# A change to a kernel

A Trainium2 kernel in Tile for eight cores. Each change is traced through the code before it is run; then its result is given, and at the end why.

## The inputs

From the reference program:

~~~python
kernel_name = 'mk_seq_preln_d1_jaxref_r8_d16aee'
_drawn_inputs = setup_float32
def setup_float32(seed: int=0):
    np.random.seed(seed)
    _w = jnp.asarray
    def _L0_attn_setup():
        import jax, jax.numpy as jnp
        import numpy as np
        LN_EPS = 1e-05
        def _phi(x):
            return jax.nn.elu(x) + 1.0
        key = jax.random.key(0)
        ks = jax.random.split(key, 5)
        B, N, D = (4, 1024, 128)
        s = 1.0 / np.sqrt(D)
        return {'H': jax.random.normal(ks[0], (B, N, D), dtype=jnp.float32), 'W_qkv': jax.random.normal(ks[1], (3 * D, D), dtype=jnp.float32) * s, 'b_qkv': jax.random.normal(ks[2], (3 * D,), dtype=jnp.float32) * 0.01, 'W_proj': jax.random.normal(ks[3], (D, D), dtype=jnp.float32) * s, 'b_proj': jax.random.normal(ks[4], (D,), dtype=jnp.float32) * 0.01, 'gamma': jnp.ones((D,), dtype=jnp.float32), 'beta': jnp.zeros((D,), dtype=jnp.float32)}
    _L0_attn_in = _L0_attn_setup()
    def _L0_ffn_setup():
        import jax, jax.numpy as jnp
        import numpy as np
        D_MODEL = 128
        HIDDEN = 512
        N_EXPERTS = 8
        TOP_K = 2
        key = jax.random.key(0)
        k_x, k_r, k_w1, k_w2 = jax.random.split(key, 4)
        x = jax.random.normal(k_x, (2, 128, D_MODEL), dtype=jnp.float32)
        Wr = jax.random.normal(k_r, (D_MODEL, N_EXPERTS), dtype=jnp.float32) * 0.02
        W1 = jax.random.normal(k_w1, (N_EXPERTS, D_MODEL, HIDDEN), dtype=jnp.float32) * 0.02
        W2 = jax.random.normal(k_w2, (N_EXPERTS, HIDDEN, D_MODEL), dtype=jnp.float32) * 0.02
        return {'x': x, 'Wr': Wr, 'W1': W1, 'W2': W2}
    _L0_ffn_in = _L0_ffn_setup()
    _d = {'L0_attn_H': _L0_attn_in['H'], 'L0_attn_W_qkv': _L0_attn_in['W_qkv'], 'L0_attn_b_qkv': _L0_attn_in['b_qkv'], 'L0_attn_W_proj': _L0_attn_in['W_proj'], 'L0_attn_b_proj': _L0_attn_in['b_proj'], 'L0_attn_gamma': _L0_attn_in['gamma'], 'L0_attn_beta': _L0_attn_in['beta'], 'L0_ffn_Wr': _L0_ffn_in['Wr'], 'L0_ffn_W1': _L0_ffn_in['W1'], 'L0_ffn_W2': _L0_ffn_in['W2']}
    _x0 = _d['L0_attn_H']
    _d['L0_attn_H'] = jax.random.normal(jax.random.fold_in(jax.random.key(0), 1), (16, 256, 128), dtype=_x0.dtype)
    del _x0
    return _d
def setup_float32(seed=0):
    import zlib
    import numpy as np
    out = dict(_drawn_inputs(seed))
    spreads = {'L0_attn_gamma': (1.0, 0.2), 'L0_attn_beta': (0.0, 0.1)}
    factors = {'L0_ffn_Wr': 4.756, 'L0_ffn_W1': 4.547, 'L0_ffn_W2': 4.492}
    for name, (base, spread) in spreads.items():
        noise = np.random.default_rng([zlib.crc32(name.encode()), seed]).standard_normal(out[name].shape)
        drawn = base * np.exp(spread * noise) if base else spread * noise
        out[name] = jnp.asarray(drawn.astype(out[name].dtype))
    for name, factor in factors.items():
        out[name] = (out[name] * factor).astype(out[name].dtype)
    return out
def setup_inputs():
    return {k: jnp.asarray(v).astype(jnp.bfloat16) for k, v in setup_float32(0).items()}
~~~

## The kernel

This version passes the check below.

~~~python
import numpy as np
import ml_dtypes
import concourse.tile as tile
import concourse.bass as bass
from concourse import mybir
BF = mybir.dt.bfloat16
F32 = mybir.dt.float32
F16 = mybir.dt.float16
I32 = mybir.dt.int32
ALU = mybir.AluOpType
ACT = mybir.ActivationFunctionType
AX = mybir.AxisListType
ET = mybir.EngineType
GROUP = [list(range(8))]
NS = 960
BIG = 12582912.0
def input_shard_spec():
    return {"L0_attn_H": (("core_a", "core_b", "hbm"), None, None)}
def _consts():
    p = np.arange(128)
    ident = np.eye(128)
    cen = ident - 1.0 / 128
    ltri = p[:, None] < p[None, :]
    h_row = p // 8
    h_col = (p // 8 % 4) * 4 + p // 32
    m = h_row[:, None] == h_col[None]
    e = np.arange(8)
    ehx = np.tile(np.concatenate([np.tile(e / 2.0, 4), -0.25 * np.ones(8)])[None], (128, 1))
    cb = np.concatenate([ident, cen, m, ltri, ehx], 1).astype(ml_dtypes.bfloat16)
    sel = np.zeros((128, 2, 2, 128))
    for t2 in range(2):
        for q in range(128):
            sel[q, t2, q % 2, q // 64 * 64 + t2 * 32 + q % 64 // 2] = 1
    sel = sel.reshape(128, 512).astype(ml_dtypes.bfloat16)
    mha = (p // 8 % 4)[:, None] == np.arange(4)[None]
    slot = p[:, None] + 128 * np.arange(8)[None]
    k = np.arange(7)
    row = np.concatenate([
        64 + 64 * e,
        [0], np.full(8, -BIG - 1),
        (k[:, None] + 6 - e[None]).ravel(),
    ])
    cf = np.concatenate([mha, slot, np.tile(row[None], (128, 1))], 1).astype(np.float32)
    return cb, sel, cf
def kernel(tc, ins, outs):
    nc = tc.nc
    H, Wqkv, bqkv = ins["L0_attn_H"], ins["L0_attn_W_qkv"], ins["L0_attn_b_qkv"]
    Wp, bp = ins["L0_attn_W_proj"], ins["L0_attn_b_proj"]
    gamma, beta = ins["L0_attn_gamma"], ins["L0_attn_beta"]
    Wr, W1, W2 = ins["L0_ffn_Wr"], ins["L0_ffn_W1"], ins["L0_ffn_W2"]
    out = outs[0]
    V, S, G, PE = nc.vector, nc.scalar, nc.gpsimd, nc.tensor
    cb_np, sel_np, cf_np = _consts()
    cbd = nc.inline_tensor(cb_np, name="cbd")
    seld = nc.inline_tensor(sel_np, name="seld")
    cfd = nc.inline_tensor(cf_np, name="cfd")
    with (
        tc.sbuf_pool(name="sb", bufs=1) as sb,
        tc.manual_schedule(engines={ET.PE, ET.SP, ET.Activation, ET.DVE, ET.Pool}),
    ):
        def T(shape, dt, name):
            return sb.tile(shape, dt, name=name)
        S.preload_act_table_set("natural_log_exp_and_others")
        h_sb = T([128, 4, 128], BF, "h_sb")
        for t in range(4):
            nc.sync.dma_start(out=h_sb[:, t], in_=H[:, t * 64:t * 64 + 64, :])
        cb = T([128, 552], BF, "cb")
        G.dma_start(out=cb[:], in_=cbd[:, :])
        wq_sb = T([128, 3, 128], BF, "wq_sb")
        G.dma_start(out=wq_sb[:], in_=Wqkv[:, :].rearrange("(s p) c -> p s c", p=128))
        wp_sb = T([128, 128], BF, "wp_sb")
        nc.sync.dma_start(out=wp_sb[:], in_=Wp[:, :])
        wr_sb = T([128, 8], BF, "wr_sb")
        nc.sync.dma_start(out=wr_sb[:], in_=Wr[:, :])
        ga_c = T([128, 1], BF, "ga_c")
        nc.sync.dma_start(out=ga_c[:], in_=gamma[:, None])
        cf = T([128, 85], F32, "cf")
        nc.sync.dma_start(out=cf[:], in_=cfd[:, :])
        be_b = T([128, 128], BF, "be_b")
        nc.sync.dma_start(out=be_b[:], in_=beta[None, :].to_broadcast([128, 128]))
        bp_c = T([128, 1], BF, "bp_c")
        nc.sync.dma_start(out=bp_c[:], in_=bp[:, None])
        be_c = T([128, 1], BF, "be_c")
        nc.sync.dma_start(out=be_c[:], in_=beta[:, None])
        wall = T([128, 2, 8, 512], BF, "wall")
        wo = T([128, 7, 2, 512], BF, "wo")
        sel = T([128, 2, 2, 128], BF, "sel")
        for e in range(8):
            nc.sync.dma_start(out=wall[:, 0, e], in_=W1[e])
        nc.sync.dma_start(out=sel[:], in_=seld[:, :].rearrange("p (a b c) -> p a b c", a=2, b=2))
        for e in range(8):
            nc.sync.dma_start(out=wall[:, 1, e].rearrange("p (c d) -> p c d", c=4), in_=W2[e].rearrange("(c p) d -> p c d", p=128))
        bqz = T([128, 384], BF, "bqz")
        V.memset(bqz[:], 0.0)
        zw = T([128, 512], BF, "zw")
        V.memset(zw[:], 0.0)
        V.memset(bqz[0:2, 0:256], 1.0)
        onesq = T([128, 128], BF, "onesq")
        V.memset(onesq[:], 1.0)
        ones16 = T([128, 128], F16, "ones16")
        V.memset(ones16[:], 1.0)
        vx = T([128, 4, 132], BF, "vx")
        V.memset(vx[:, :, 128:132], 1.0)
        lg = T([128, 4, 9], F32, "lg")
        V.memset(lg[:], -3e38)
        rst = T([128, 4, 9], F32, "rst")
        V.memset(rst[:], 0.0)
        V.memset(rst[:, :, 0:1], -3e38)
        eps = T([128, 1], F32, "eps")
        V.memset(eps[:], 1e-5)
        mone = T([128, 1], F32, "mone")
        V.memset(mone[:], -1.0)
        mo = T([128, 9], F32, "mo")
        V.memset(mo[:], 7.0)
        xg = T([128, 1024], BF, "xg")
        ysl = T([128, 8, 128], BF, "ysl")
        V.memset(ysl[64:128, 7], 0.0)
        G.dma_start(out=bqz[0:1, 256:384].rearrange("o (hb ha v) -> o hb ha v", hb=4, ha=4),
                    in_=bqkv[256:384].rearrange("(ha hb v) -> hb ha v", hb=4, ha=4)[None])
        G.dma_start(out=bqz[0:1, 0:256], in_=bqkv[None, 0:256])
        ioi = T([128, NS], I32, "ioi")
        G.iota(ioi[:], pattern=[[1, NS]], base=0, channel_multiplier=0)
        iof = T([128, NS], F16, "iof")
        G.tensor_copy(iof[:], ioi[:])
        ident, cen, mask, ltri, ehx = cb[:, 0:128], cb[:, 128:256], cb[:, 256:384], cb[:, 384:512], cb[:, 512:552]
        mha, slot = cf[:, 0:4], cf[:, 4:12]
        thr8, soff, k56 = cf[:, 12:20], cf[:, 20:29], cf[:, 29:85].rearrange("p (k e) -> p k e", k=7)
        with tc.psum_pool(name="ps", bufs=1) as ps:
            wm = ps.tile([128, 512], F32, name="wm", tag="b1")
            def warm(n, cols=256):
                for _ in range(n):
                    PE.matmul(wm[:, 0:cols], lhsT=zw[:, 0:128], rhs=zw[:, 0:cols], start=True, stop=True)
            warm(13)
            HT_ps = ps.tile([128, 512], BF, name="HT_ps", tag="b2")
            for t in range(4):
                PE.transpose(HT_ps[:, t * 128:(t + 1) * 128], h_sb[:, t], ident)
            wT_ps = ps.tile([128, 384], BF, name="wT_ps", tag="b0")
            for s in range(3):
                PE.transpose(wT_ps[:, s * 128:(s + 1) * 128], wq_sb[:, s], ident)
            k_ps = [ps.tile([128, 2, 128], F32, name=f"k_ps{i}", tag=f"b{6 + i}") for i in range(2)]
            for i in range(2):
                PE.matmul(k_ps[i][:], lhsT=onesq[:], rhs=bqz[:, 128:256].unsqueeze(1).to_broadcast([128, 2, 128]), start=True, stop=False)
            wc_ps = ps.tile([128, 8], F32, name="wc_ps", tag="b3")
            PE.matmul(wc_ps[:], lhsT=cen, rhs=wr_sb[:], start=True, stop=True)
            st1 = T([128, 4, 6], F32, "st1")
            mv1 = T([128, 4, 2], F32, "mv1")
            r1 = T([128, 4], F32, "r1")
            xn = T([128, 4, 128], BF, "xn")
            for i in range(2):
                sl = slice(2 * i, 2 * i + 2)
                for t in (2 * i, 2 * i + 1):
                    V.bn_stats(st1[:, t], h_sb[:, t])
                for t in (2 * i, 2 * i + 1):
                    V.bn_aggr(mv1[:, t], st1[:, t])
                S.activation(r1[:, sl], mv1[:, sl, 1], ACT.Ln, bias=eps[:])
                S.activation(r1[:, sl], r1[:, sl], ACT.Exp, scale=-0.5)
            for t in range(4):
                V.tensor_scalar(xn[:, t], h_sb[:, t], mv1[:, t, 0:1], r1[:, t:t + 1], op0=ALU.subtract, op1=ALU.mult)
            HT = T([128, 512], BF, "HT")
            wT = T([128, 384], BF, "wT")
            S.copy(wT[:, 0:256], wT_ps[:, 0:256])
            S.copy(
                wT[:, 256:384].rearrange("p (hb ha v) -> p ha hb v", hb=4, ha=4),
                wT_ps[:, 256:384].rearrange("p (ha hb v) -> p ha hb v", hb=4, ha=4),
            )
            wrc = T([128, 8], F32, "wrc")
            S.copy(wrc[:], wc_ps[:])
            wpz = T([128, 4, 128], BF, "wpz")
            wpv = wp_sb[:].rearrange("e (it ig i2 v) -> e it i2 ig v", it=2, ig=4, i2=2)
            for k in range(4):
                G.tensor_copy(wpz[:, k].rearrange("p (a b c) -> p a b c", a=4, b=4), wpv[:, k // 2, k % 2].unsqueeze(2).to_broadcast([128, 4, 4, 8]))
            gaf = T([128, 1], F32, "gaf")
            G.tensor_copy(gaf[:], ga_c[:])
            gm9 = T([128, 9], F32, "gm9")
            G.tensor_scalar(gm9[:, 8:9], gaf[:], 1.0 / 128, None, op0=ALU.mult)
            G.tensor_scalar(gm9[:, 0:8], wrc[:], gaf[:], None, op0=ALU.mult)
            gmb = T([128, 137], BF, "gmb")
            G.tensor_copy(gmb[:, 128:137], gm9[:])
            gml = T([128, 9], BF, "gml")
            G.tensor_tensor(gml[:], gm9[:], gmb[:, 128:137], op=ALU.subtract)
            wrh = T([128, 8], BF, "wrh")
            G.tensor_copy(wrh[:], wrc[:])
            wrl = T([128, 8], BF, "wrl")
            G.tensor_tensor(wrl[:], wrc[:], wrh[:], op=ALU.subtract)
            q1 = T([128, 4], F32, "q1")
            G.tensor_scalar(q1[:], r1[:], 1.0, None, op0=ALU.add)
            xT_ps = [ps.tile([128, 256], BF, name=f"xT_ps{i}", tag=f"b{5 - i}") for i in range(2)]
            xT = T([128, 512], BF, "xT")
            wz1_ps = ps.tile([128, 4, 128], F32, name="wz1_ps", tag="b0")
            wzb = T([128, 2, 4, 128], BF, "wzb")
            for t in range(2):
                PE.transpose(xT_ps[0][:, t * 128:(t + 1) * 128], xn[:, t], ident)
            S.copy(xT[:, 0:256], xT_ps[0][:])
            for k in range(4):
                PE.matmul(wz1_ps[:, k], lhsT=wpz[:, k], rhs=cen, start=True, stop=True)
            for t in range(2):
                PE.transpose(xT_ps[1][:, t * 128:(t + 1) * 128], xn[:, 2 + t], ident)
            V.tensor_copy(xT[:, 256:512], xT_ps[1][:])
            V.tensor_copy(HT[:], HT_ps[:])
            S.copy(wzb[:, 0], wz1_ps[:])
            V.tensor_scalar(gmb[:, 0:128], cen, gaf[:], None, op0=ALU.mult)
            ek = T([128, 4, 128], BF, "ek")
            kk = T([128, 4, 128], BF, "kk")
            v_ps = ps.tile([128, 4, 128], F32, name="v_ps", tag="b2")
            PE.matmul(v_ps[:], lhsT=onesq[:], rhs=bqz[:, 256:384].unsqueeze(1).to_broadcast([128, 4, 128]), start=True, stop=False)
            for t in range(4):
                PE.matmul(k_ps[t // 2][:, t % 2], lhsT=xT[:, t * 128:(t + 1) * 128], rhs=wT[:, 128:256], start=False, stop=t % 2 == 1)
            for t in range(4):
                PE.matmul(v_ps[:, t], lhsT=xT[:, t * 128:(t + 1) * 128], rhs=wT[:, 256:384], start=False, stop=t == 3)
            q_ps = ps.tile([128, 512], F32, name="q_ps", tag="b0")
            PE.matmul(q_ps[:], lhsT=bqz[:, 0:128], rhs=onesq[:].unsqueeze(1).to_broadcast([128, 4, 128]), start=True, stop=False)
            xv = xT[:].rearrange("p (t b r i) -> p b i t r", t=4, b=2, r=4)
            for b in range(2):
                PE.matmul(q_ps[:, b * 256:(b + 1) * 256], lhsT=wT[:, 0:128], rhs=xv[:, b], start=False, stop=b == 1)
            R_ps = ps.tile([128, 137], F32, name="R_ps", tag="b3")
            PE.matmul(R_ps[:], lhsT=cen, rhs=gmb[:], start=True, stop=False)
            PE.matmul(R_ps[:, 128:137], lhsT=cen, rhs=gml[:], start=False, stop=True)
            Rb = T([128, 137], BF, "Rb")
            Rl = T([128, 9], BF, "Rl")
            for i in range(2):
                sl = slice(2 * i, 2 * i + 2)
                S.activation(ek[:, sl], k_ps[i][:], ACT.Exp, bias=mone[:])
                V.scalar_tensor_tensor(kk[:, sl], k_ps[i][:], 1.0, ek[:, sl], op0=ALU.max, op1=ALU.min)
            eqq = T([128, 512], BF, "eqq")
            S.activation(eqq[:], q_ps[:], ACT.Exp, bias=mone[:])
            S.copy(vx[:, :, 0:128], v_ps[:])
            S.copy(Rb[:], R_ps[:])
            g_ps = [ps.tile([128, 132], F32, name=f"g_ps{b}", tag=f"b{5 - b}") for b in range(2)]
            for t in range(4):
                for b in range(2):
                    PE.matmul(g_ps[b][:, 128:129], lhsT=kk[b * 64:(b + 1) * 64, t], rhs=vx[b * 64:(b + 1) * 64, t, 128:129], start=t == 0, stop=t == 3)
            qT = T([128, 512], BF, "qT")
            V.scalar_tensor_tensor(qT[:], q_ps[:], 1.0, eqq[:], op0=ALU.max, op1=ALU.min)
            kden = T([128, 2, 128], BF, "kden")
            kvbd = T([128, 2, 128], BF, "kvbd")
            for b in range(2):
                V.tensor_scalar(kden[:, b], mask, g_ps[b][:, 128:129], None, op0=ALU.mult)
            for t in range(4):
                for b in range(2):
                    PE.matmul(g_ps[b][:, 0:128], lhsT=kk[b * 64:(b + 1) * 64, t], rhs=vx[b * 64:(b + 1) * 64, t, 0:128], start=t == 0, stop=t == 3)
            V.tensor_tensor(Rl[:], R_ps[:, 128:137], Rb[:, 128:137], op=ALU.subtract)
            for b in range(2):
                V.tensor_tensor(kvbd[:, b], g_ps[b][:, 0:128], mask, op=ALU.mult)
            wz1 = T([128, 4, 4, 128], BF, "wz1")
            wz2 = T([128, 4, 4, 128], BF, "wz2")
            wz3 = T([128, 4, 2, 4, 9], BF, "wz3")
            def masked(eng, dst, src, ha):
                eng.tensor_scalar(dst[:, ha], src, mha[:, ha:ha + 1], None, op0=ALU.mult)
            bsum = T([128, 1], F32, "bsum")
            V.tensor_reduce(bsum[:], be_b[:], axis=AX.X, op=ALU.add)
            D_ps = ps.tile([128, 2, 2, 2, 4, 16], F32, name="D_ps", tag="b6")
            U_ps = ps.tile([128, 2, 2, 2, 4, 16], F32, name="U_ps", tag="b7")
            qv = qT[:].rearrange("p (b it ig i2 j) -> p b ig it i2 j", b=2, it=2, ig=4, i2=2)
            def heads(dst, w_):
                for b in range(2):
                    for hb in range(4):
                        for ig in range(4):
                            PE.matmul(dst[ig * 32:ig * 32 + 32, :, :, b, hb, :], lhsT=w_[:, b, hb * 32:hb * 32 + 32], rhs=qv[:, b, ig],
                                      start=True, stop=True)
            wz2_ps = ps.tile([128, 4, 128], F32, name="wz2_ps", tag="b3")
            for k in range(4):
                PE.matmul(wz2_ps[:, k], lhsT=wpz[:, k], rhs=Rb[:, 0:128], start=True, stop=True)
            S.copy(wzb[:, 1], wz2_ps[:])
            heads(D_ps, kden)
            heads(U_ps, kvbd)
            for ha in range(4):
                masked(V, wz1, wzb[:, 0], ha)
            mix = ps.tile([128, 76], F32, name="mix", tag="b3")
            wz3_ps, lb_ps = mix[:, 0:36].rearrange("p (k c) -> p k c", k=4), mix[:, 36:76].rearrange("p (k c) -> p k c", k=5)
            for k in range(4):
                PE.matmul(wz3_ps[:, k], lhsT=wpz[:, k], rhs=Rb[:, 128:137], start=True, stop=False)
                PE.matmul(wz3_ps[:, k], lhsT=wpz[:, k], rhs=Rl[:], start=False, stop=True)
            for t in range(4):
                for n, r in enumerate((wrh, wrl)):
                    PE.matmul(lb_ps[:, t], lhsT=HT[:, t * 128:(t + 1) * 128], rhs=r[:], start=n == 0, stop=n == 1)
            for n, r in enumerate((wrh, wrl)):
                PE.matmul(lb_ps[:, 4], lhsT=be_c[:].to_broadcast([128, 128]), rhs=r[:], start=n == 0, stop=n == 1)
            wz3b = T([128, 2, 4, 9], BF, "wz3b")
            V.tensor_copy(wz3b[:, 0], wz3_ps)
            V.tensor_tensor(wz3b[:, 1], wz3_ps, wz3b[:, 0], op=ALU.subtract)
            rinv = T([128, 2, 256], F32, "rinv")
            oT = T([128, 4, 128], BF, "oT")
            Dh = D_ps[:].rearrange("p it i2 b hb j -> p it (i2 b hb j)")
            Uh = U_ps[:].rearrange("p it i2 b hb j -> p it (i2 b hb j)")
            for it in range(2):
                S.activation(rinv[:, it], Dh[:, it], ACT.Ln)
            for it in range(2):
                S.activation(rinv[:, it], rinv[:, it], ACT.Exp, scale=-1.0)
            for it in range(2):
                V.scalar_tensor_tensor(oT[:, 2 * it:2 * it + 2].rearrange("p a b -> p (a b)"), rinv[:, it], 1e6, Uh[:, it], op0=ALU.min, op1=ALU.mult)
            for ha in range(4):
                masked(V, wz3, wz3b[:], ha)
            for ha in (0, 1):
                masked(V, wz2, wzb[:, 1], ha)
            for ha in (2, 3):
                S.activation(wz2[:, ha], wzb[:, 1], ACT.Copy, scale=mha[:, ha:ha + 1])
            lgb = T([128, 4, 8], F32, "lgb")
            V.tensor_tensor(lgb[:], lb_ps[:, 0:4], q1[:].unsqueeze(2).to_broadcast([128, 4, 8]), op=ALU.mult)
            V.tensor_tensor(lgb[:], lgb[:], lb_ps[:, 4].unsqueeze(1).to_broadcast([128, 4, 8]), op=ALU.add)
            base = T([128, 4, 128], F32, "base")
            for t in range(4):
                G.tensor_scalar(base[:, t], h_sb[:, t], mv1[:, t, 0:1], q1[:, t:t + 1], op0=ALU.subtract, op1=ALU.mult)
            bmean = T([128, 1], F32, "bmean")
            G.tensor_scalar(bmean[:], bsum[:], 1.0 / 128, None, op0=ALU.mult)
            bcen = T([128, 128], F32, "bcen")
            G.tensor_scalar(bcen[:], be_b[:], bmean[:], None, op0=ALU.subtract)
            G.tensor_tensor(base[:], base[:], bcen[:].unsqueeze(1).to_broadcast([128, 4, 128]), op=ALU.add)
            mub = T([128, 4], F32, "mub")
            G.tensor_scalar(mub[:], mv1[:, :, 0], bmean[:], None, op0=ALU.add)
            P1 = [ps.tile([128, 2, 128], F32, name=f"P1{i}", tag=f"b{4 * i}") for i in range(2)]
            P3 = ps.tile([128, 4, 9], F32, name="P3", tag="b2")
            P2 = ps.tile([128, 4, 128], F32, name="P2", tag="b5")
            bpl = bp_c[:].to_broadcast([128, 128])
            for dst, r, n in ((P1[0], cen, 2), (P1[1], cen, 2), (P2, Rb[:, 0:128], 4)):
                PE.matmul(dst[:], lhsT=bpl, rhs=r.unsqueeze(1).to_broadcast([128, n, 128]), start=True, stop=False)
            for n, r in enumerate((Rb[:, 128:137], Rl[:])):
                PE.matmul(P3[:], lhsT=bpl, rhs=r.unsqueeze(1).to_broadcast([128, 4, 9]), start=n == 0, stop=False)
            for ks, hs in (((0, 1), (2, 3, 0, 1)), ((2, 3), (2, 3)), ((2, 3), (0, 1))):
                for k in ks:
                    for ha in hs:
                        PE.matmul(P1[ha // 2][:, ha % 2], lhsT=oT[:, k], rhs=wz1[:, ha, k], start=False, stop=k == 3 and ha % 2 == 1)
            for hl in range(2):
                for k in range(4):
                    for ha in range(4):
                        PE.matmul(P3[:, ha], lhsT=oT[:, k], rhs=wz3[:, ha, hl, k], start=False, stop=hl == 1 and k == 3 and ha == 3)
            for ha in range(4):
                for k in range(4):
                    PE.matmul(P2[:, ha], lhsT=oT[:, k], rhs=wz2[:, ha, k], start=False, stop=k == 3 and ha == 3)
            ss2 = T([128, 4], F32, "ss2")
            st2 = T([128, 2, 6], F32, "st2")
            mv2 = T([128, 2, 2], F32, "mv2")
            junk = T([128, 4, 128], BF, "junk")
            for t in range(2):
                S.activation(junk[:, t], P1[0][:, t], ACT.Square, accum_out=ss2[:, t:t + 1])
            for t in range(2):
                V.bn_stats(st2[:, t], P1[1][:, t])
            for t in range(2):
                V.bn_aggr(mv2[:, t], st2[:, t])
            r2 = T([128, 4], F32, "r2")
            S.activation(r2[:, 0:2], ss2[:, 0:2], ACT.Ln, bias=eps[:], scale=1.0 / 128)
            S.activation(r2[:, 2:4], mv2[:, :, 1], ACT.Ln, bias=eps[:])
            S.activation(r2[:], r2[:], ACT.Exp, scale=-0.5)
            lgv = lg[:, :, 1:9]
            V.tensor_tensor(lgv, P3[:, :, 0:8], r2[:].unsqueeze(2).to_broadcast([128, 4, 8]), op=ALU.mult)
            V.tensor_tensor(lgv, lgv, lgb[:], op=ALU.add)
            seen = T([128, 4, 9], F32, "seen")
            V.tensor_tensor_scan(seen[:].rearrange("p a b -> p (a b)"), rst[:].rearrange("p a b -> p (a b)"), lg[:].rearrange("p a b -> p (a b)"), 0.0, op0=ALU.add, op1=ALU.max)
            m1 = seen[:, :, 8]
            eq = T([128, 4, 9], F32, "eq")
            V.tensor_tensor(eq[:], seen[:], m1.unsqueeze(2).to_broadcast([128, 4, 9]), op=ALU.is_equal)
            oh = T([128, 4, 8], BF, "oh")
            V.tensor_tensor(oh[:], eq[:, :, 1:9], eq[:, :, 0:8], op=ALU.subtract)
            mu = T([128, 4], F32, "mu")
            V.tensor_tensor(mu[:], P3[:, :, 8], r2[:], op=ALU.mult)
            t1 = T([128, 4, 128], F32, "t1")
            xs = T([128, 4, 128], F32, "xs")
            ss3 = T([128, 4], F32, "ss3")
            for t in range(4):
                S.activation(t1[:, t], P2[:, t], ACT.Copy, scale=r2[:, t:t + 1])
                G.tensor_tensor(xs[:, t], t1[:, t], base[:, t], op=ALU.add)
            for t in range(4):
                S.activation(junk[:, t], xs[:, t], ACT.Square, accum_out=ss3[:, t:t + 1])
            r3 = T([128, 4], F32, "r3")
            S.activation(r3[:], ss3[:], ACT.Ln, bias=eps[:], scale=1.0 / 128)
            S.activation(r3[:], r3[:], ACT.Exp, scale=-0.5)
            xc = T([128, 4, 128], BF, "xc")
            G.tensor_copy(xc[:], xs[:])
            S.preload_act_table_set("gelu_and_others")
        with tc.psum_pool(name="fps", bufs=1, reuse_waits="tile") as fp:
            rk = fp.tile([128, 5, 8], F32, name="rk", tag="rk")
            PE.matmul(rk[:].rearrange("p a b -> p (a b)"), lhsT=onesq[:], rhs=ehx, start=True, stop=False)
            for u in range(4):
                PE.matmul(rk[:, u + 1:5], lhsT=onesq[:], rhs=oh[:, u].unsqueeze(1).to_broadcast([128, 4 - u, 8]), start=False, stop=False)
            PE.matmul(rk[:, 0:4], lhsT=ltri, rhs=oh[:], start=False, stop=True)
            V.tensor_scalar(mo[:, 1:9], rk[:, 4], 0.9985 / 64, BIG, op0=ALU.mult, op1=ALU.add)
            ge = T([128, 4, 8], F32, "ge")
            V.tensor_tensor(ge[:], rk[:, 0:4], thr8.unsqueeze(1).to_broadcast([128, 4, 8]), op=ALU.is_ge)
            cum = T([128, 9], F32, "cum")
            V.tensor_tensor_scan(cum[:], soff, mo[:], 0.0, op0=ALU.add, op1=ALU.add)
            V.tensor_tensor(ge[:], ge[:], oh[:], op=ALU.mult)
            ro = T([128, 4, 16], F32, "ro")
            V.tensor_tensor(ro[:, :, 0:8], rk[:, 0:4], oh[:], op=ALU.mult)
            V.scalar_tensor_tensor(ro[:, :, 8:16], cum[:, 0:8].unsqueeze(1).to_broadcast([128, 4, 8]), 64.0, ge[:], op0=ALU.mult, op1=ALU.mult)
            pos = T([128, 4], F32, "pos")
            V.tensor_reduce(pos[:], ro[:], axis=AX.X, op=ALU.add)
            le = T([128, 7, 8], F32, "le")
            V.tensor_tensor(le[:], cum[:, 1:9].unsqueeze(1).to_broadcast([128, 7, 8]), k56, op=ALU.is_le)
            eoff = T([128, 7], F32, "eoff")
            V.tensor_reduce(eoff[:], le[:], axis=AX.X, op=ALU.add)
            eoi = T([128, 7], I32, "eoi")
            V.tensor_scalar(eoi[:], eoff[:], 7.0, None, op0=ALU.min)
            for k in range(7):
                reg = nc.sync.value_load(eoi[0:1, k:k + 1], min_val=0, max_val=7)
                nc.sync.dma_start(out=wo[:, k].unsqueeze(2), in_=wall[:, :, bass.ds(reg, 1)])
            P_ = [T([128, NS], BF, f"P{t}") for t in range(4)]
            xg_ps = [fp.tile([128, 512], F32, name=f"xg_ps{i}", tag=f"x{i}") for i in range(2)]
            half = (slice(0, 512), slice(512, NS))
            dg = T([128, 4, 128], F16, "dg")
            for i in range(2):
                n = half[i].stop - half[i].start
                for t in range(4):
                    V.tensor_scalar(P_[t][:, half[i]], iof[:, half[i]], pos[:, t:t + 1], r3[:, t:t + 1], op0=ALU.is_equal, op1=ALU.mult)
                    PE.matmul(xg_ps[i][:, 0:n], lhsT=xc[:, t], rhs=P_[t][:, half[i]], start=t == 0, stop=t == 3)
                S.copy(xg[:, half[i]], xg_ps[i][:, 0:n])
                if i == 0:
                    for t in range(4):
                        V.tensor_scalar(dg[:, t], ident, pos[:, t:t + 1], None, op0=ALU.mult)
            lg2 = T([128, 4, 8], F32, "lg2")
            V.scalar_tensor_tensor(lg2[:], oh[:], -1e30, lgv, op0=ALU.mult, op1=ALU.add)
            m2 = T([128, 4], F32, "m2")
            V.tensor_reduce(m2[:], lg2[:], axis=AX.X, op=ALU.max)
            z = T([128, 4], F32, "z")
            V.tensor_tensor(z[:], m1, m2[:], op=ALU.subtract)
            V.tensor_tensor(z[:], z[:], r3[:], op=ALU.mult)
            S.activation(z[:], z[:], ACT.Tanh, scale=0.5)
            zb = T([128, 4], BF, "zb")
            pr_ps = fp.tile([128, 2, 2, 2, 64], F32, name="pr_ps", tag="pr")
            prow = T([128, 512], F16, "prow")
            PT = [T([128, 512], BF, f"PT{s}") for s in range(8)]
            xz = T([128, 4, 128], BF, "xz")
            def w(layer, tl, c):
                return wall[:, layer, tl, c * 128:c * 128 + 128] if tl < 8 else wo[:, tl - 8, layer, c * 128:c * 128 + 128]
            h_ps, hT = {}, {}
            def layer1(pr):
                n = 2 if pr < 7 else 1
                h_ps[pr] = fp.tile([128, 4, 128], F32, name=f"h_ps{pr}", tag="h", bufs=2)
                hT[pr] = T([128, 4, 128], BF, f"hT{pr}")
                for q in range(n):
                    for c in range(4):
                        PE.matmul(h_ps[pr][:, c, q * 64:q * 64 + 64], lhsT=w(0, 2 * pr + q, c), rhs=xg[:, pr * 128 + q * 64:pr * 128 + q * 64 + 64], start=True, stop=True)
                S.activation(hT[pr][:, :, 0:64 * n], h_ps[pr][:, :, 0:64 * n], ACT.Gelu)
            def layer2(pr0):
                for pr in (pr0, pr0 + 1):
                    n = 2 if pr < 7 else 1
                    for c in range(4):
                        for q in range(n):
                            PE.matmul(y_ps[q * 64:q * 64 + 64, pr % 4], lhsT=hT[pr][:, c, q * 64:q * 64 + 64], rhs=w(1, 2 * pr + q, c), start=c == 0, stop=c == 3)
                if pr0 < 6:
                    V.tensor_copy(ysl[:, pr0:pr0 + 2], y_ps[:, pr0 % 4:pr0 % 4 + 2])
                else:
                    V.tensor_copy(ysl[:, 6], y_ps[:, 2])
                    V.tensor_copy(ysl[0:64, 7], y_ps[0:64, 3])
            def perm(pr):
                V.tensor_scalar(PT[pr][:], prow[:], slot[:, pr:pr + 1], None, op0=ALU.is_equal)
            def unsort(pr):
                for a in range(2):
                    for s in range(2):
                        PE.matmul(out_ps[2 * a + s][:], lhsT=PT[pr][:, a * 256 + s:a * 256 + 256:2], rhs=ysl[:, pr], start=pr == 0, stop=pr == 7)
            G.tensor_tensor(mu[:], mu[:], mub[:], op=ALU.add)
            for t in range(4):
                G.tensor_scalar(xz[:, t], xs[:, t], mu[:, t:t + 1], None, op0=ALU.add)
            for t in range(4):
                PE.matmul(pr_ps[:, t // 2, :, t % 2, :], lhsT=ones16[:], rhs=dg[:, t], start=True, stop=True)
            S.copy(prow[:], pr_ps[:].rearrange("p a b t r -> p (a b t r)"))
            V.tensor_scalar(zb[:], z[:], 0.5, 0.5, op0=ALU.mult, op1=ALU.add)
            layer1(0)
            layer1(1)
            zp_ps = fp.tile([128, 4], F32, name="zp_ps", tag="y0")
            X_ps = fp.tile([128, 4, 128], F32, name="X_ps", tag="x1")
            zp = T([128, 4], F32, "zp")
            X = T([128, 4, 128], F32, "X")
            y_ps = fp.tile([128, 4, 128], F32, name="y_ps", tag="x0")
            perm(0)
            perm(1)
            layer2(0)
            layer1(2)
            layer1(3)
            perm(2)
            perm(3)
            for k in range(4):
                a, s = divmod(k, 2)
                for t2 in range(2):
                    PE.matmul(zp_ps[:, k:k + 1], lhsT=sel[:, t2, s], rhs=zb[:, 2 * a + t2:2 * a + t2 + 1], start=t2 == 0, stop=t2 == 1)
            V.tensor_copy(zp[:], zp_ps[:])
            out_ps = [fp.tile([128, 128], F32, name=f"out_ps{t}", tag=g) for t, g in enumerate(("rk", "pr", "sp", "y0"))]
            layer2(2)
            layer1(4)
            layer1(5)
            perm(4)
            perm(5)
            unsort(0)
            unsort(1)
            layer2(4)
            layer1(6)
            layer1(7)
            perm(6)
            perm(7)
            for k in range(4):
                a, s = divmod(k, 2)
                for t2 in range(2):
                    PE.matmul(X_ps[:, k], lhsT=sel[:, t2, s], rhs=xz[:, 2 * a + t2], start=t2 == 0, stop=t2 == 1)
            S.copy(X[:], X_ps[:])
            unsort(2)
            unsort(3)
            layer2(6)
            for pr in range(4, 8):
                unsort(pr)
            res = [T([128, 2, 128], BF, f"res{a}") for a in range(2)]
            every = [T([128, 8, 256], BF, f"every{a}") for a in range(2)]
            for k in range(4):
                V.scalar_tensor_tensor(res[k // 2][:, k % 2], out_ps[k][:], zp[:, k:k + 1], X[:, k], op0=ALU.mult, op1=ALU.add)
            with tc.collective(replica_groups=GROUP, shared_outs=[e[:] for e in every], sems=2) as cc:
                for a in range(2):
                    inc = cc.remote_dma_broadcast_einops(every[a][:], res[a][:].rearrange("p s d -> p (s d)"), remote_sem=cc.sems[a], repeat="R p f -> S p R f")
                    cc.wait_inc(cc.sems[a], inc, acquire=[every[a][:]])
            ov = out.rearrange("(r b) (a y s) d -> a b y r (s d)", r=8, b=2, a=2, s=2)
            for a in range(2):
                for b, eng in ((0, nc.sync), (1, nc.scalar)):
                    eng.dma_start(out=ov[a, b], in_=every[a][b * 64:(b + 1) * 64])
~~~

## The check

Each version is built for the chip and then run in the instruction-level simulator with its race detector on. The run must end, and the outputs must be finite and agree with the reference within bounds. A version can fail by a data race, a semaphore race, a deadlock, NaN or inf, wrong values, a read of memory that it has not written, or a refusal by the build. The simulator fills memory that was never written with NaN and refuses most reads of bytes that still belong to an earlier tile. Tile gives a tile its slot at its first write; tiles of one tag take their slots in the order in which the code first writes them, while other ready work may be reordered; a deadlock over slots is found when the kernel is built.

## Change 1, to the kernel above

~~~diff
--- before.py
+++ after.py
@@ -62,12 +62,12 @@
             return sb.tile(shape, dt, name=name)
         S.preload_act_table_set("natural_log_exp_and_others")
         h_sb = T([128, 4, 128], BF, "h_sb")
-        for t in range(4):
-            nc.sync.dma_start(out=h_sb[:, t], in_=H[:, t * 64:t * 64 + 64, :])
+        for b in range(2):
+            nc.sync.dma_start(out=h_sb[b * 64:(b + 1) * 64], in_=H[b].rearrange("(t r) d -> r t d", t=4))
         cb = T([128, 552], BF, "cb")
-        G.dma_start(out=cb[:], in_=cbd[:, :])
+        nc.sync.dma_start(out=cb[:], in_=cbd[:, :])
         wq_sb = T([128, 3, 128], BF, "wq_sb")
-        G.dma_start(out=wq_sb[:], in_=Wqkv[:, :].rearrange("(s p) c -> p s c", p=128))
+        nc.sync.dma_start(out=wq_sb[:], in_=Wqkv[:, :].rearrange("(s p) c -> p s c", p=128))
         wp_sb = T([128, 128], BF, "wp_sb")
         nc.sync.dma_start(out=wp_sb[:], in_=Wp[:, :])
         wr_sb = T([128, 8], BF, "wr_sb")
@@ -126,8 +126,8 @@
         mha, slot = cf[:, 0:4], cf[:, 4:12]
         thr8, soff, k56 = cf[:, 12:20], cf[:, 20:29], cf[:, 29:85].rearrange("p (k e) -> p k e", k=7)
         with tc.psum_pool(name="ps", bufs=1) as ps:
-            wm = ps.tile([128, 512], F32, name="wm", tag="b1")
             def warm(n, cols=256):
+                wm = ps.tile([128, 512], F32, name=f"wm{nc.next_id()}", tag="b1")
                 for _ in range(n):
                     PE.matmul(wm[:, 0:cols], lhsT=zw[:, 0:128], rhs=zw[:, 0:cols], start=True, stop=True)
             warm(13)
@@ -154,9 +154,9 @@
                     V.bn_aggr(mv1[:, t], st1[:, t])
                 S.activation(r1[:, sl], mv1[:, sl, 1], ACT.Ln, bias=eps[:])
                 S.activation(r1[:, sl], r1[:, sl], ACT.Exp, scale=-0.5)
+            HT = T([128, 512], BF, "HT")
             for t in range(4):
                 V.tensor_scalar(xn[:, t], h_sb[:, t], mv1[:, t, 0:1], r1[:, t:t + 1], op0=ALU.subtract, op1=ALU.mult)
-            HT = T([128, 512], BF, "HT")
             wT = T([128, 384], BF, "wT")
             S.copy(wT[:, 0:256], wT_ps[:, 0:256])
             S.copy(
@@ -201,7 +201,7 @@
             V.tensor_scalar(gmb[:, 0:128], cen, gaf[:], None, op0=ALU.mult)
             ek = T([128, 4, 128], BF, "ek")
             kk = T([128, 4, 128], BF, "kk")
-            v_ps = ps.tile([128, 4, 128], F32, name="v_ps", tag="b2")
+            v_ps = ps.tile([128, 4, 128], F32, name="v_ps", tag="b3")
             PE.matmul(v_ps[:], lhsT=onesq[:], rhs=bqz[:, 256:384].unsqueeze(1).to_broadcast([128, 4, 128]), start=True, stop=False)
             for t in range(4):
                 PE.matmul(k_ps[t // 2][:, t % 2], lhsT=xT[:, t * 128:(t + 1) * 128], rhs=wT[:, 128:256], start=False, stop=t % 2 == 1)
@@ -212,7 +212,7 @@
             xv = xT[:].rearrange("p (t b r i) -> p b i t r", t=4, b=2, r=4)
             for b in range(2):
                 PE.matmul(q_ps[:, b * 256:(b + 1) * 256], lhsT=wT[:, 0:128], rhs=xv[:, b], start=False, stop=b == 1)
-            R_ps = ps.tile([128, 137], F32, name="R_ps", tag="b3")
+            R_ps = ps.tile([128, 137], F32, name="R_ps", tag="b2")
             PE.matmul(R_ps[:], lhsT=cen, rhs=gmb[:], start=True, stop=False)
             PE.matmul(R_ps[:, 128:137], lhsT=cen, rhs=gml[:], start=False, stop=True)
             Rb = T([128, 137], BF, "Rb")
@@ -226,28 +226,29 @@
             S.copy(vx[:, :, 0:128], v_ps[:])
             S.copy(Rb[:], R_ps[:])
             g_ps = [ps.tile([128, 132], F32, name=f"g_ps{b}", tag=f"b{5 - b}") for b in range(2)]
-            for t in range(4):
-                for b in range(2):
-                    PE.matmul(g_ps[b][:, 128:129], lhsT=kk[b * 64:(b + 1) * 64, t], rhs=vx[b * 64:(b + 1) * 64, t, 128:129], start=t == 0, stop=t == 3)
-            qT = T([128, 512], BF, "qT")
-            V.scalar_tensor_tensor(qT[:], q_ps[:], 1.0, eqq[:], op0=ALU.max, op1=ALU.min)
+            k1_ps = ps.tile([128, 2], F32, name="k1_ps", tag="b6")
+            warm(2)
+            for b in range(2):
+                for t in range(4):
+                    PE.matmul(k1_ps[:, b:b + 1], lhsT=kk[b * 64:(b + 1) * 64, t], rhs=vx[b * 64:(b + 1) * 64, t, 128:129], start=t == 0, stop=t == 3)
+            warm(4)
             kden = T([128, 2, 128], BF, "kden")
             kvbd = T([128, 2, 128], BF, "kvbd")
             for b in range(2):
-                V.tensor_scalar(kden[:, b], mask, g_ps[b][:, 128:129], None, op0=ALU.mult)
+                V.tensor_scalar(kden[:, b], mask, k1_ps[:, b:b + 1], None, op0=ALU.mult)
+            qT = T([128, 512], BF, "qT")
+            V.scalar_tensor_tensor(qT[:], q_ps[:], 1.0, eqq[:], op0=ALU.max, op1=ALU.min)
             for t in range(4):
                 for b in range(2):
                     PE.matmul(g_ps[b][:, 0:128], lhsT=kk[b * 64:(b + 1) * 64, t], rhs=vx[b * 64:(b + 1) * 64, t, 0:128], start=t == 0, stop=t == 3)
-            V.tensor_tensor(Rl[:], R_ps[:, 128:137], Rb[:, 128:137], op=ALU.subtract)
             for b in range(2):
                 V.tensor_tensor(kvbd[:, b], g_ps[b][:, 0:128], mask, op=ALU.mult)
+            V.tensor_tensor(Rl[:], R_ps[:, 128:137], Rb[:, 128:137], op=ALU.subtract)
             wz1 = T([128, 4, 4, 128], BF, "wz1")
             wz2 = T([128, 4, 4, 128], BF, "wz2")
             wz3 = T([128, 4, 2, 4, 9], BF, "wz3")
             def masked(eng, dst, src, ha):
                 eng.tensor_scalar(dst[:, ha], src, mha[:, ha:ha + 1], None, op0=ALU.mult)
-            bsum = T([128, 1], F32, "bsum")
-            V.tensor_reduce(bsum[:], be_b[:], axis=AX.X, op=ALU.add)
             D_ps = ps.tile([128, 2, 2, 2, 4, 16], F32, name="D_ps", tag="b6")
             U_ps = ps.tile([128, 2, 2, 2, 4, 16], F32, name="U_ps", tag="b7")
             qv = qT[:].rearrange("p (b it ig i2 j) -> p b ig it i2 j", b=2, it=2, ig=4, i2=2)
@@ -257,15 +258,15 @@
                         for ig in range(4):
                             PE.matmul(dst[ig * 32:ig * 32 + 32, :, :, b, hb, :], lhsT=w_[:, b, hb * 32:hb * 32 + 32], rhs=qv[:, b, ig],
                                       start=True, stop=True)
-            wz2_ps = ps.tile([128, 4, 128], F32, name="wz2_ps", tag="b3")
-            for k in range(4):
-                PE.matmul(wz2_ps[:, k], lhsT=wpz[:, k], rhs=Rb[:, 0:128], start=True, stop=True)
-            S.copy(wzb[:, 1], wz2_ps[:])
             heads(D_ps, kden)
             heads(U_ps, kvbd)
-            for ha in range(4):
+            wz2_ps = ps.tile([128, 4, 128], F32, name="wz2_ps", tag="b2")
+            for k in range(4):
+                PE.matmul(wz2_ps[:, k], lhsT=wpz[:, k], rhs=Rb[:, 0:128], start=True, stop=True)
+            warm(3)
+            for ha in range(3):
                 masked(V, wz1, wzb[:, 0], ha)
-            mix = ps.tile([128, 76], F32, name="mix", tag="b3")
+            mix = ps.tile([128, 76], F32, name="mix", tag="b1")
             wz3_ps, lb_ps = mix[:, 0:36].rearrange("p (k c) -> p k c", k=4), mix[:, 36:76].rearrange("p (k c) -> p k c", k=5)
             for k in range(4):
                 PE.matmul(wz3_ps[:, k], lhsT=wpz[:, k], rhs=Rb[:, 128:137], start=True, stop=False)
@@ -275,9 +276,6 @@
                     PE.matmul(lb_ps[:, t], lhsT=HT[:, t * 128:(t + 1) * 128], rhs=r[:], start=n == 0, stop=n == 1)
             for n, r in enumerate((wrh, wrl)):
                 PE.matmul(lb_ps[:, 4], lhsT=be_c[:].to_broadcast([128, 128]), rhs=r[:], start=n == 0, stop=n == 1)
-            wz3b = T([128, 2, 4, 9], BF, "wz3b")
-            V.tensor_copy(wz3b[:, 0], wz3_ps)
-            V.tensor_tensor(wz3b[:, 1], wz3_ps, wz3b[:, 0], op=ALU.subtract)
             rinv = T([128, 2, 256], F32, "rinv")
             oT = T([128, 4, 128], BF, "oT")
             Dh = D_ps[:].rearrange("p it i2 b hb j -> p it (i2 b hb j)")
@@ -286,10 +284,17 @@
                 S.activation(rinv[:, it], Dh[:, it], ACT.Ln)
             for it in range(2):
                 S.activation(rinv[:, it], rinv[:, it], ACT.Exp, scale=-1.0)
+            S.copy(wzb[:, 1], wz2_ps[:])
+            masked(V, wz1, wzb[:, 0], 3)
             for it in range(2):
                 V.scalar_tensor_tensor(oT[:, 2 * it:2 * it + 2].rearrange("p a b -> p (a b)"), rinv[:, it], 1e6, Uh[:, it], op0=ALU.min, op1=ALU.mult)
+            wz3b = T([128, 2, 4, 9], BF, "wz3b")
+            V.tensor_copy(wz3b[:, 0], wz3_ps)
+            V.tensor_tensor(wz3b[:, 1], wz3_ps, wz3b[:, 0], op=ALU.subtract)
             for ha in range(4):
                 masked(V, wz3, wz3b[:], ha)
+            bsum = T([128, 1], F32, "bsum")
+            V.tensor_reduce(bsum[:], be_b[:], axis=AX.X, op=ALU.add)
             for ha in (0, 1):
                 masked(V, wz2, wzb[:, 1], ha)
             for ha in (2, 3):
@@ -307,8 +312,9 @@
             G.tensor_tensor(base[:], base[:], bcen[:].unsqueeze(1).to_broadcast([128, 4, 128]), op=ALU.add)
             mub = T([128, 4], F32, "mub")
             G.tensor_scalar(mub[:], mv1[:, :, 0], bmean[:], None, op0=ALU.add)
+            warm(2)
             P1 = [ps.tile([128, 2, 128], F32, name=f"P1{i}", tag=f"b{4 * i}") for i in range(2)]
-            P3 = ps.tile([128, 4, 9], F32, name="P3", tag="b2")
+            P3 = ps.tile([128, 4, 9], F32, name="P3", tag="b3")
             P2 = ps.tile([128, 4, 128], F32, name="P2", tag="b5")
             bpl = bp_c[:].to_broadcast([128, 128])
             for dst, r, n in ((P1[0], cen, 2), (P1[1], cen, 2), (P2, Rb[:, 0:128], 4)):
~~~

### Trace

1. Hunks in order.
 - Loads: `h_sb` arrives in two 64-partition DMAs instead of four; `cb` and `wq_sb` move from the Pool queue to SP.
 - `warm` makes a fresh `wm` tile (tag b1) at each call.
 - The `HT` declaration moves up.
 - `v_ps` moves from b2 to b3, `R_ps` from b3 to b2.
 - Key sums go to a new `k1_ps` [128,2] on b6, with loop order b, then t; `warm(2)` and `warm(4)` surround them. `kden` reads `k1_ps`; `qT` and `Rl` move later.
 - `wz2_ps` moves from b3 to b2, after the heads; `warm(3)` is added; three masks of `wz1` come here and the fourth later.
 - `mix` moves from b3 to b1; `wz3b`, `S.copy(wzb[:, 1]...)` and `bsum` move later.
 - `warm(2)` is added; `P3` moves from b2 to b3.

2. Loads. H's shard is [2,256,128]. `H[b].rearrange("(t r) d -> r t d", t=4)` is [64,4,128], and `h_sb[b * 64:(b + 1) * 64]` is [64,4,128]. For b=1, t=3, r=63, row 255 of H[1] lands at partition 127, column 3. The old form put `H[:, 192:256]` at `h_sb[:, 3]`, with partition b*64+r: the same place. Each partition lies in dim 0. The DMAs moved to SP are plain copies without a cast, so the hardware descriptor path takes them. Their readers wait through Tile's dependencies.

3. b1. Tiles are `wm` (13 matmuls), `wm` for 2, 4 and 3, then `mix`, then `wm` for the last 2. Could a `wm` ask for the slot too early? None has a reader, so each is done after its own PE writes, and PE runs in order. The last `wm` comes after `mix`, so it waits for readers of `mix`: `wz3b` (two V instructions) and `lgb` (two V instructions). Do those depend on anything PE issues after that warm? `lgb` uses `q1` and `lb_ps`; V work ahead of it includes `wz1`, `oT`, `wz3b`, `wz3`, `bsum` and `wz2`. `oT` needs `rinv`, made by S from `D_ps`, and `Uh`; both heads precede. `wz2` needs `wzb[:, 1]`, which S copies from `wz2_ps`, also before. No cycle: PE merely stalls before `P1`.

4. b3. Tiles are `wc_ps`, `xT`'s none (those use b5, b4), `v_ps`, `P3`. `v_ps` is first written by the bias matmul; `wc_ps` is read by `S.copy(wrc[:], wc_ps[:])`, earlier on S and needing only the first matmuls. `P3` waits for `S.copy(vx[:, :, 0:128], v_ps[:])`, well before. The order holds.

5. b2. Tiles are `HT_ps`, `R_ps`, `wz2_ps`. `R_ps` is written after `V.tensor_copy(HT[:], HT_ps[:])`, which waits on PE transposes already issued. `wz2_ps` waits for `S.copy(Rb...)` and for the moved `Rl`. `Rl` follows `kvbd` on V, and `kvbd` needs the `g_ps` matmuls, issued before the heads. PE reaches `wz2_ps` after all of that, so there is no circular wait. `Rl` is first read in the `wz3_ps` matmuls, later in the code than its write.

6. b6 slot. Tiles are `k_ps[0]`, `k1_ps`, `D_ps`. `k1_ps` waits for the `ek` and `kk` reads of `k_ps[0]`, which k1's own operand `kk` needs anyway. `D_ps` waits for both `kden` instructions, its operand too. No deadlock and no stale tile.

7. Accumulation in `k1_ps`. Hand run: b=0, t=0 has start=True and clears the bits of bank b6; t=1 and t=2 add; t=3 stops with column 0 complete. Then b=1, t=0 clears the bank's bits again, but column 0's data stays, and nothing adds to it afterwards. The sums are right arithmetically: column b holds sum over t of `kk[b*64:(b+1)*64, t]` against ones. `kden` then takes an fp32 [128,1] pointer scalar, which V may read from PSUM.

8. Where do those eight matmuls sit in the array? `lhsT=kk[b * 64:(b + 1) * 64, t]` has K=64, and its start partition fixes the row tile: b=0 uses rows 0–63, b=1 rows 64–127. Output is M=128, all four quadrants, for both. The passing text wrote b=0 into `g_ps[0]` (b5) and b=1 into `g_ps[1]` (b4): one bank per row tile. The changed text writes both into `k1_ps[:, b:b + 1]`, one tile and one bank, b6, in the same quadrants.

9. Is anything between the two row tiles? The sequence is (b0,t0) (b0,t1) (b0,t2) (b0,t3) (b1,t0) … (b1,t3). At the fourth-to-fifth step the row group changes with no other instruction between. The Trainium skill's PSUM page states that different row tiles may not access one PSUM bank at the same time, that software must synchronise them, and that such writes were measured to raise the collision error or, at 1–2 columns, to give silently wrong sums. Here each write is one column.

10. Does Tile order them? Two instructions of one tensor engine get queue order only, and its bank tracking is said to suffice except across row tiles, each of which needs its own PSUM tile. Does the b-outer loop help? It cuts the alternations to one crossing but leaves that crossing. The skill's tensor engine page says matmuls complete in program order, yet those in distinct row groups run concurrently with starts about 4 ns apart; completion order does not keep the two writes from overlapping. Semaphores could separate them only if (b1,t0) waited for something that shows (b0,t3) finished; its inputs `kk` and `vx` were both finished beforehand. After `warm(2)` the eight issue back to back. The suspicion stands.

11. Other K=64 matmuls: the `g_ps[b][:, 0:128]` loop alternates row tiles, but into b5 and b4, so each bank sees one row tile. `warm(4)` writes b1 with K=128. `g_ps` column 128 is no longer written or read.

12. Remaining moves. `wz1` ha=3 is masked before `oT`, and its first reader is a `P1` matmul for ha=3, later. `bsum` is written on V before G's `bmean` in the code. `wz3b` precedes the `wz3` masks. `mix` groups run in pairs, start then stop, none open across another. `wzb[:, 1]` is copied on S before either `wz2` reader. The name call `nc.next_id()` cannot be checked from the printed lines.

13. Weighing. Slots, shapes and values trace clean. The fault is `k1_ps`: row tiles 0–63 and 64–127 write bank b6 with nothing separating them at the b=0 to b=1 crossing, on every schedule, since PE order is fixed. The forecast is a PSUM bank conflict reported as a race; the doubt is whether the detector counts a single in-order crossing on one engine.

Verdict before the run: it fails with a data race (chance of passing: 27 in 100).

### Result

The version failed with a data race.

~~~text
concourse.bass_interp.WorkerRaceCondition: Worker process crashed during simulation: 1 (exit code 1), 2 (exit code 1), 3 (exit code 1), 4 (exit code 1), 5 (exit code 1), 6 (exit code 1), 7 (exit code 1), 8 (exit code 1)
Worker 1 raised bass_rust.PsumBankConflict: PSUM bank conflict (core 0): PE WRITE(k1_ps_300) and the earlier PE WRITE(k1_ps_300) both use PSUM bank 3, partitions 0-31, and nothing orders them: the earlier instruction is PE instruction #102 and engine PE is only synchronized with PE instructions through #72. PSUM collision: two Tensor Engine matmuls from different row tiles (stationary operands at SBUF partitions 0 and 64, tiling mode 64x128) write the same PSUM bank quadrant (partitions 0-127 and 0-127) without ordering. The PE array runs different row tiles of one tiling mode concurrently; on [cut]
Prior Instruction I-308 :  PE Matmult out=[dt.float32@k1_ps_300_set:[[2, 128], [1, 1]]] in=[dt.bfloat16@vx_150_set+524:[[528, 64], [1, 1]], dt.bfloat16@kk_270_set+384:[[512, 64], [1, 128]]] start_tensor_calc=False stop_tensor_calc=True tile_size=(64, 128) tile_position=(0, 0) ldweights=False  layer=timed_kernel
Current Instruction I-309 :  PE Matmult out=[dt.float32@k1_ps_300_set+1:[[2, 128], [1, 1]]] in=[dt.bfloat16@vx_150_set+33920:[[528, 64], [1, 1]], dt.bfloat16@kk_270_set+32768:[[512, 64], [1, 128]]] start_tensor_calc=True stop_tensor_calc=False tile_size=(64, 128) tile_position=(64, 0) ldweights=False  layer=timed_kernel
Prior Instruction Traceback:
File "kernel.py", line 233, in kernel
PE.matmul(k1_ps[:, b:b + 1], lhsT=kk[b * 64:(b + 1) * 64, t], rhs=vx[b * 64:(b + 1) * 64, t, 128:129], start=t == 0, stop=t == 3)
~~~

## Trying a fix

Steps 8 to 10 found it: I-308 is (b0,t3), tile_position (0, 0); I-309 is (b1,t0), tile_position (64, 0). Both write k1_ps, reported in bank 3; the earlier is PE #102, while synchronization reaches only #72. Here each row tile gets its own bank.

~~~diff
--- before.py
+++ after.py
@@ -227,14 +227,14 @@
             S.copy(Rb[:], R_ps[:])
             g_ps = [ps.tile([128, 132], F32, name=f"g_ps{b}", tag=f"b{5 - b}") for b in range(2)]
-            k1_ps = ps.tile([128, 2], F32, name="k1_ps", tag="b6")
+            k1_ps = [ps.tile([128, 1], F32, name=f"k1_ps{b}", tag=f"b{6 + b}") for b in range(2)]
             warm(2)
             for b in range(2):
                 for t in range(4):
-                    PE.matmul(k1_ps[:, b:b + 1], lhsT=kk[b * 64:(b + 1) * 64, t], rhs=vx[b * 64:(b + 1) * 64, t, 128:129], start=t == 0, stop=t == 3)
+                    PE.matmul(k1_ps[b][:], lhsT=kk[b * 64:(b + 1) * 64, t], rhs=vx[b * 64:(b + 1) * 64, t, 128:129], start=t == 0, stop=t == 3)
             warm(4)
             kden = T([128, 2, 128], BF, "kden")
             kvbd = T([128, 2, 128], BF, "kvbd")
             for b in range(2):
-                V.tensor_scalar(kden[:, b], mask, k1_ps[:, b:b + 1], None, op0=ALU.mult)
+                V.tensor_scalar(kden[:, b], mask, k1_ps[b][:], None, op0=ALU.mult)
             qT = T([128, 512], BF, "qT")
             V.scalar_tensor_tensor(qT[:], q_ps[:], 1.0, eqq[:], op0=ALU.max, op1=ALU.min)
~~~

Rows 0 to 63 now write only the b6 tile and rows 64 to 127 only the b7 tile. The second waits for the `ek` and `kk` reads of `k_ps[1]`, which precede it. `D_ps` and `U_ps` wait for the two `kden` reads, issued before the heads. Both tags already exist, so eight banks still suffice. The remaining risk is a fault in the other moved tiles that this early stop hid; the traced slot orders make that unlikely. Chance of passing: 88 in 100.

The patched version passed the check.

The pass confirms that with `k1_ps[0]` on b6 and `k1_ps[1]` on b7 the detector finds no conflict; the patched version was not run on a chip. The patch cures the fault: each bank takes one row tile. It adds a wait of `U_ps` for the `kden` read of `k1_ps[1]`, which the earlier `heads(D_ps, kden)` needs anyway. Nothing of the change is given up, and no other place needs mending: the `g_ps` loop already keeps two banks.

## Why change 1 failed

The deciding rule is on the Trainium skill's PSUM page: different row tiles may not access one bank at the same time, and software must synchronise them. Queue order on PE does not do that.

Before the change the key sums went to `g_ps[b][:, 128:129]`, tags b5 and b4, one bank per row tile.

A chip could give wrong sums as well: the measurement named in step 9 found silently wrong sums at 1–2 columns per matmul, and each write here is one column. This kernel was not run on a chip.

The trace in hindsight. Steps 8 to 10 decided it, and they hold. The result settles the doubt in step 13: the detector does count a single in-order crossing on one engine. It also settles the `nc.next_id()` line that step 12 left open, since the version was built and reached simulation. A deadlock over slots would have been found at the build, so the failing version has none, as steps 3 to 6 traced. Its run stopped at the crossing and tested nothing beyond it; the patched version passes with b1, b2 and b3 unchanged.

To carry over. When outputs of matmuls whose operands have K below 128 and lie in different row tiles of one tiling mode are merged into one PSUM tile, check that each row tile keeps its own bank, or that a wait or an explicit drain makes the later write start after the earlier one has finished; one change of row tile on the same PSUM bank quadrant with no wait or drain between is enough to collide, whatever the loop order.
